# A change to a kernel

A Trainium2 kernel in Tile. Each change is traced through the code before it is run; then its result is given, and at the end why.

## The inputs

The reference program's inputs, by name, type and shape:

~~~text
x: float32 [32, 112, 256]
ctx_1024: float32 [32, 375, 256]
L0_attn_W_qkv: float32 [256, 768]
L0_attn_W_out: float32 [256, 256]
L0_xattn_Wq: float32 [256, 256]
L0_xattn_Wkv: float32 [256, 512]
L0_xattn_Wo: float32 [256, 256]
L0_xattn_rel_bias: float32 [32, 16]
L0_ffn_router_w: float32 [8, 256]
L0_ffn_gate_w: float32 [8, 256, 512]
L0_ffn_gate_b: float32 [8, 512]
L0_ffn_up_w: float32 [8, 256, 512]
L0_ffn_up_b: float32 [8, 512]
L0_ffn_down_w: float32 [8, 512, 256]
L0_ffn_down_b: float32 [8, 256]
~~~

## The kernel

This version passes the check below. Parts that the changes do not touch are left out, as marked.

~~~python
from contextlib import ExitStack
from functools import partial
import numpy as np
import concourse.bass as bass
import concourse.tile as tile
from concourse import mybir
from concourse.masks import make_identity
from concourse._compat import with_exitstack
F32 = mybir.dt.float32
I32 = mybir.dt.int32
AF = mybir.ActivationFunctionType
ALU = mybir.AluOpType
AX = mybir.AxisListType
PSUM = bass.MemoryType.PSUM
DRAM = bass.MemoryType.DRAM
B, S, D = 32, 112, 256
H, DH = 16, 16
K = 375
WINDOW = 64
NBUCKET = 32
E, FF = 8, 512
P = 128
GB = 4
NG = B // GB
GT = GB * S
KC = 125
NKC = K // KC
NC2 = D // P
NFC = FF // P
NREL = S + K - 1
# ... lines 31 to 36 stand in the diff
NPAIR = 14
NHALF = 15
NT = NPAIR + NHALF
NB = 2 * NPAIR + NHALF
TOK = B * S
ROW = D + 1 + E
NONE = E * CAP
IN_ORDER = {mybir.EngineType.PE, mybir.EngineType.DVE, mybir.EngineType.Activation}
FILLS = 28
WROW = NC2 * FF * 2 + NFC * D + 2 * NFC
def _bucket(rel):
    n = abs(rel)
    starts = (12, 16, 23, 32, 46, 64, 91)
    b = n if n < 8 else 8 + sum(n >= s for s in starts)
    return b + (16 if rel > 0 else 0)
def _one_hot_buckets():
    t = np.zeros((NBUCKET, NREL), np.float32)
    for j in range(NREL):
        t[_bucket(K - 1 - j), j] = 1.0
    return t
def _head_parity():
    odd = (np.arange(P) // DH) % 2
# ... lines 59 to 66 left out
    w_out: bass.AP,
    wq: bass.AP,
    wkv: bass.AP,
    wo: bass.AP,
    rel_bias: bass.AP,
    router_t: bass.AP,
    expert_w: bass.AP,
    down_b: bass.AP,
    one_hot: bass.AP,
    parity: bass.AP,
    out: bass.AP,
):
    nc = tc.nc
# ... lines 80 to 89 stand in the diff
    make_identity(nc, ident)
    par = const.tile([P, 2], F32, name="par")
    nc.sync.dma_start(par, parity)
    loose = {}
    def pool_order():
        traced = nc.cur_bb.bb.instructions
        mark, before_these, these, group = traced[-1], [], [], None
        def queue():
            nonlocal mark, before_these, these, group
            k = len(traced)
            while traced[k - 1] is not mark:
                k -= 1
            mark = traced[-1]
            for ins in traced[k:]:
                if ins.engine != mybir.EngineType.Pool:
                    continue
                own = loose.get(ins.name)
                if own is None or own != group:
                    before_these, these, group = these or before_these, [], own
                these.append(ins)
                for other in before_these:
                    tc.add_manual_dep(
                        ins, other.name,
# ... lines 113 to 118 left out
    keep = ctx.enter_context(tc.tile_pool(name="keep", bufs=1))
    small = ctx.enter_context(tc.tile_pool(name="small", bufs=3))
    dram = ctx.enter_context(tc.tile_pool(name="dram", bufs=1, space=DRAM))
    ps_sc = ctx.enter_context(tc.tile_pool(name="ps_sc", bufs=4, space=PSUM))
    ps_tr = ctx.enter_context(tc.tile_pool(name="ps_tr", bufs=2, space=PSUM))
    ps_pj = ctx.enter_context(tc.tile_pool(name="ps_pj", bufs=2, space=PSUM))
    def whole(name, shape, pattern, base=0, channel=0):
        i = keep.tile(shape, I32, tag="whole", name=f"{name}_i")
        nc.gpsimd.iota(i, pattern=pattern, base=base, channel_multiplier=channel)
        f = keep.tile(shape, F32, name=name)
        nc.gpsimd.tensor_copy(f, i)
        return f
    def over(v, shape, axis):
        return v.unsqueeze(axis).to_broadcast(shape)
    def row_of(ap):
        return bass.IndirectOffsetOnAxis(ap=ap, axis=0)
    with ExitStack() as att, ExitStack() as own_att:
        wpool = att.enter_context(tc.tile_pool(name="wpool", bufs=1))
        one = att.enter_context(tc.tile_pool(name="one", bufs=1))
        two = att.enter_context(tc.tile_pool(name="two", bufs=2))
        selfp = own_att.enter_context(tc.tile_pool(name="selfp", bufs=1, side="right"))
        def weight(name, ap, n, pool=wpool):
            t = pool.tile([P, NC2, n], F32, tag=name, name=name)
            nc.sync.dma_start(t, ap.rearrange("(c p) n -> p c n", p=P))
            return t
        w_qkv_sb = weight("w_qkv_sb", w_qkv, 3 * D, selfp)
        w_out_sb = weight("w_out_sb", w_out, D, selfp)
        hot = two.tile([NBUCKET, NREL], F32, tag="ct", name="hot")
        nc.sync.dma_start(hot, one_hot)
        rb = wpool.tile([NBUCKET, H], F32, name="rb")
        nc.sync.dma_start(rb, rel_bias)
        wq_sb = weight("wq_sb", wq, D)
        wkv_sb = weight("wkv_sb", wkv, 2 * D)
        wo_sb = weight("wo_sb", wo, D)
# ... lines 153 to 159 stand in the diff
        wmask = selfp.tile([S, S], F32, name="wmask")
        nc.gpsimd.memset(wmask, 0.0)
        nc.gpsimd.affine_select(
            out=wmask, in_=wmask, compare_op=ALU.is_ge, fill=MASKED,
            base=0, pattern=[[-1, S]], channel_multiplier=1,
        )
        nc.gpsimd.affine_select(
            out=wmask, in_=wmask, compare_op=ALU.is_gt, fill=MASKED,
            base=WINDOW, pattern=[[1, S]], channel_multiplier=-1,
        )
        before = keep.tile([S, E, E], F32, name="before")
        nc.gpsimd.memset(before, 1.0)
        nc.gpsimd.affine_select(
            out=before, in_=before, compare_op=ALU.is_gt, fill=0.0,
            base=0, pattern=[[1, E], [-1, E]], channel_multiplier=0,
        )
        earlier = keep.tile([S, S], F32, name="earlier")
        nc.gpsimd.memset(earlier, 1.0)
        nc.gpsimd.affine_select(
            out=earlier, in_=earlier, compare_op=ALU.is_gt, fill=0.0,
            base=0, pattern=[[1, S]], channel_multiplier=-1,
        )
        ones = keep.tile([S, P], F32, name="ones")
# ... lines 183 to 185 left out
        zeros = wpool.tile([P, ROW], F32, name="zeros")
        nc.gpsimd.memset(zeros, 0.0)
        nc.sync.dma_start(xslots[NONE:NONE + 1, :], zeros[0:1, :])
        for h in range(2):
            nc.sync.dma_start(out[TOK + h * P:TOK + (h + 1) * P, :], zeros[:, :D])
        number = whole("number", [S, B], [[S, B]], channel=1)
        vps = ps_pj.tile([P, 512], F32, tag="pj", name="vps")
        nc.tensor.matmul(vps[:H, :NREL], rb, hot, start=True, stop=True)
        by_rel = two.tile([H, NREL], F32, tag="ct", name="by_rel")
        nc.vector.tensor_copy(by_rel, vps[:H, :NREL])
        by_rel_d = dram.tile([H, NREL], F32, name="by_rel_d")
        nc.sync.dma_start(by_rel_d, by_rel)
        bias = wpool.tile([S, H, K], F32, name="bias")
        nc.sync.dma_start(
            bias,
            bass.AP(
                tensor=by_rel_d.tensor, offset=by_rel_d.offset,
                ap=[[1, S], [NREL, H], [1, K]],
            ),
        )
        all_sent, scored = [], {}
        def follow(ins, others, reason):
            for other in others:
                tc.add_manual_dep(
                    ins, other.name,
                    mybir.DependencyInfo(mybir.DependencyClass.Sync, mybir.DependencyReason.DATA),
                    reason=reason,
                )
        def padded(name, rows, n, pool=wpool):
            t = pool.tile([rows, n, H, 2 * DH], F32, name=name)
            nc.gpsimd.memset(t, 0.0)
            nc.gpsimd.memset(t[:, :, :, DH:DH + 1], 1.0)
            return t
        v_self = padded("v_self", S, GB, selfp)
        v_cross = [padded(f"v_cross{i}", KC, NKC) for i in range(2)]
        normed, self_in, cross_q, keys, turned, avs = {}, {}, {}, {}, {}, {}
        def norm(g, n):
            xg = xs[g]
            st = small.tile([S, GB, nc.vector.BN_STATS_DIM], F32, tag="st", name=f"st{g}_{n}")
# ... lines 225 to 231 stand in the diff
            nc.gpsimd.tensor_scalar(rstd, mv[:, :, 1], EPS, None, op0=ALU.add)
            nc.gpsimd.tensor_tensor(rstd, rstd, neghalf, op=ALU.pow)
            nc.gpsimd.tensor_tensor(shift, mv[:, :, 0], rstd, op=ALU.mult)
            nc.gpsimd.tensor_scalar(shift, shift, -1.0, None, op0=ALU.mult)
            normed[g, n] = xn, rstd, shift
        def scale(g, n, b2):
            xn, rstd, shift = normed[g, n][:3]
            for b in (2 * b2, 2 * b2 + 1):
                nc.scalar.activation(
                    xn[:, b, :D], xs[g][:, b, :], AF.Identity,
                    bias=shift[:, b:b + 1], scale=rstd[:, b:b + 1],
                )
            if b2 == 1:
                normed[g, n] = [xn]
        def norm_t(g, n, c):
            if c == 0:
                normed[g, n].append(keep.tile([P, NC2, GT], F32, tag="xnT", name=f"xnT{g}_{n}"))
            xn, xnT = normed[g, n]
            tp = ps_pj.tile([P, GB, S], F32, tag="pj", name=f"tp{g}_{n}_{c}")
            for b in range(GB):
                nc.tensor.transpose(tp[:, b, :], xn[:, b, c * P:(c + 1) * P], ident[:S, :S])
            nc.scalar.copy(xnT[:, c, :], tp.rearrange("p b s -> p (b s)"))
        def project(ps, w, xT):
            for k in range(NC2):
                nc.tensor.matmul(ps, w[:, k, :], xT[:, k, :], start=(k == 0), stop=(k == NC2 - 1))
        def by_parity(dst, ps):
# ... lines 258 to 275 stand in the diff
            xnT = normed[g, 1][1]
            ps = ps_pj.tile([S, 2, D], F32, tag="pj", name=f"vps{g}_{b2}")
            for i in range(2):
                b = 2 * b2 + i
                for k in range(NC2):
                    nc.tensor.matmul(
                        ps[:, i, :], xnT[:, k, b * S:(b + 1) * S], w_qkv_sb[:, k, 2 * D:3 * D],
                        start=(k == 0), stop=(k == NC2 - 1),
                    )
            nc.scalar.copy(
                v_self[:, 2 * b2:2 * b2 + 2, :, 0:DH],
                ps.rearrange("q i (h d) -> q i h d", d=DH),
            )
        def cross_queries(g, c):
            if c == 0:
                cross_q[g] = two.tile([P, NC2, 2, GT], F32, tag="q_cross", name=f"q_cross{g}")
            ps = ps_pj.tile([P, GT], F32, tag="pj", name=f"q2ps{g}_{c}")
            project(ps, wq_sb[:, :, c * P:(c + 1) * P], normed[g, 2][1])
            by_parity(cross_q[g][:, c], ps)
        def load_context(g, b):
            ct = two.tile([P, NC2, K], F32, tag="ct", name=f"ct{g}_{b}")
            nc.sync.dma_start(ct, ctx_t[g * GB + b].rearrange("(c p) k -> p c k", p=P))
            keys[g, b] = [ct]
        def cross_k(g, b, c):
            if c == 0:
                keys[g, b].append(two.tile([P, NC2, K], F32, tag="kT", name=f"kT{g}_{b}"))
            ct, kT = keys[g, b]
            ps = ps_pj.tile([P, K], F32, tag="pj", name=f"k2ps{g}_{b}_{c}")
            project(ps, wkv_sb[:, :, c * P:(c + 1) * P], ct)
            nc.scalar.copy(kT[:, c, :], ps)
        def cross_v(g, b, js):
            ct = keys[g, b][0]
            ps = ps_pj.tile([KC, len(js), D], F32, tag="pj", name=f"v2ps{g}_{b}_{js[0]}")
            for i, j in enumerate(js):
                for k in range(NC2):
                    nc.tensor.matmul(
                        ps[:, i, :], ct[:, k, j * KC:(j + 1) * KC], wkv_sb[:, k, D:2 * D],
                        start=(k == 0), stop=(k == NC2 - 1),
                    )
            nc.scalar.copy(
# ... lines 316 to 445 stand in the diff
        def choose(g):
            xnT = normed[g, 3][1]
            lg = ps_pj.tile([S, GB, E], F32, tag="pj", name=f"lg{g}")
            for b in range(GB):
                for k in range(2):
                    nc.tensor.matmul(
                        lg[:, b, :], xnT[:, k, b * S:(b + 1) * S], rw_sb[:, k, :],
                        start=(k == 0), stop=(k == NC2 - 1),
                    )
            top = small.tile([S, GB], F32, tag="top", name=f"top{g}")
            pr = small.tile([S, GB, E], F32, tag="pr", name=f"pr{g}")
            nc.vector.tensor_reduce(top, lg, AX.X, ALU.max)
            nc.vector.tensor_tensor(
                pr, lg, top.unsqueeze(2).to_broadcast([S, GB, E]), op=ALU.subtract
            )
            nc.scalar.activation(pr, pr, AF.Exp)
            probs[g] = [pr]
        def rank(g):
            pr = probs[g][0]
            tot = small.tile([S, GB], F32, tag="tot", name=f"tot{g}")
            nc.vector.tensor_reduce(tot, pr, AX.X, ALU.add)
            nc.vector.reciprocal(tot, tot)
            nc.gpsimd.tensor_tensor(
                pr, pr, tot.unsqueeze(2).to_broadcast([S, GB, E]), op=ALU.mult
            )
            mine = pr.unsqueeze(3).to_broadcast(four)
            other = pr.unsqueeze(2).to_broadcast(four)
            gt = small.tile(four, F32, tag="gt", name=f"gt{g}", bufs=1)
            eq = small.tile(four, F32, tag="eq", name=f"eq{g}", bufs=1)
# ... lines 475 to 477 left out
        def front(g):
            pr, gt, eq = probs[g]
            nc.gpsimd.tensor_tensor(
                eq, eq, before.unsqueeze(1).to_broadcast(four), op=ALU.mult
            )
            nc.gpsimd.tensor_tensor(gt, gt, eq, op=ALU.add)
        def gate(g):
            pr, gt, _ = probs.pop(g)
            rank = small.tile([S, GB, E], F32, tag="rank", name=f"rank{g}")
            nc.vector.tensor_reduce(rank, gt, AX.X, ALU.add)
            picks = small.tile([S, 2, GB, E], F32, tag="picks", name=f"picks{g}")
            nc.vector.tensor_scalar(picks[:, 0], rank, 0.5, None, op0=ALU.is_lt)
            nc.vector.tensor_scalar(picks[:, 1], rank, 1.5, None, op0=ALU.is_lt)
            nc.gpsimd.tensor_tensor(pr, pr, picks[:, 1], op=ALU.mult)
            picked[g] = picks
            gates_of[g] = pr
        def weight_gates(g):
            pr = gates_of[g]
            tot2 = small.tile([S, GB], F32, tag="tot", name=f"tot2{g}")
            nc.vector.tensor_reduce(tot2, pr, AX.X, ALU.add)
            nc.vector.tensor_scalar(tot2, tot2, 1e-9, None, op0=ALU.add)
            nc.vector.reciprocal(tot2, tot2)
            xn = normed[g, 3][0]
            gates = xn[:, :, D + 1:]
            nc.gpsimd.tensor_tensor(
                gates, pr, tot2.unsqueeze(2).to_broadcast([S, GB, E]), op=ALU.mult
            )
            nc.gpsimd.tensor_copy(xn[:, :, D], number[:, g * GB:(g + 1) * GB])
            gates_of[g] = gates
        rows_of = {}
        def count(g):
            count = ps_pj.tile([P, 2, GB * E], F32, tag="pj", name=f"count{g}")
# ... lines 510 to 512 left out
            row = small.tile([S, GB, E], F32, tag="row", name=f"row{g}")
            for b in range(GB):
                cols = slice(b * E, (b + 1) * E)
                nc.vector.tensor_tensor(
                    row[:, b, :], count[:S, 0, cols], taken[:S], op=ALU.add
                )
                nc.vector.tensor_tensor(taken, taken, count[:, 1, cols], op=ALU.add)
            rows_of[g] = row
        def address(g):
            row, picks = rows_of[g], picked.pop(g)
            part = small.tile([S, 2, GB, E], F32, tag="part", name=f"part{g}")
            at = small.tile([S, 2, GB], F32, tag="at", name=f"at{g}")
            for k in range(2):
                nc.gpsimd.tensor_tensor(part[:, k], row, picks[:, k], op=ALU.mult)
            nc.gpsimd.tensor_tensor(part[:, 1], part[:, 1], part[:, 0], op=ALU.subtract)
            nc.vector.tensor_reduce(at, part, AX.X, ALU.add)
            to = small.tile([S, 2, GB], I32, tag="to", name=f"to{g}")
            nc.vector.tensor_copy(to, at)
            rows_of[g] = to
        def send(g, b):
            to, xn = rows_of[g], normed[g, 3][0]
            for k in range(2):
                sent = nc.gpsimd.indirect_dma_start(
                    out=xslots, out_offset=bass.IndirectOffsetOnAxis(
                        ap=to[:, k, b:b + 1], axis=0),
                    in_=xn[:, b, :], in_offset=None,
                )
                tc.declare_no_dep(sent.ins, group="sent", reason="rows differ")
                tc.add_to_no_dep_group("sent", sent.ins)
                all_sent.append(sent.ins)
                loose[sent.ins.name] = "sent"
        def blank(i, after):
            n = NONE // FILLS
            part = xslots[i * n:(i + 1) * n, :].rearrange("(p n) d -> p n d", p=P)
# ... lines 547 to 549 left out
        def turn_gates(g):
            gates = gates_of.pop(g)
            tp = ps_pj.tile([E, GB, S], F32, tag="pj", name=f"gtp{g}")
# ... lines 553 to 557 left out
        def down_bias(g):
            gT = turned_gates.pop(g)
            for b2 in range(GB // 2):
                ps = ps_pj.tile([S, 2, D], F32, tag="pj", name=f"dbps{g}_{b2}")
# ... lines 562 to 565 left out
                half = xs[g][:, 2 * b2:2 * b2 + 2, :]
# ... lines 567 to 589 left out
        nc.gpsimd.affine_select(
            out=upto, in_=upto, compare_op=ALU.is_ge, fill=0.0,
            base=0, pattern=[[1, E], [-1, E]], channel_multiplier=0,
        )
        plans = {}
        def tmp(name, shape, **kw):
            return keep.tile(shape, F32, tag=name, name=f"{name}{len(plans)}", **kw)
# ... lines 597 to 603 left out
        def lay_out(which, npair, nhalf, start, have, pairs_of, blocks_of):
            kinds = [(0, npair, slice(0, npair), 2)]
# ... lines 606 to 633 left out
            own, past = tmp("own", [P, nt, E], bufs=2), tmp("past", [P, nt, E])
# ... lines 635 to 652 left out
            weigh_i = keep.tile([P, nt], I32, tag="weigh", name=f"weigh{which}", bufs=2)
# ... lines 654 to 658 left out
            for name in ("shift", "rest"):
                part = tmp("part_of", [P, nt, E])
# ... lines 661 to 669 left out
            there, rows = tmp("there", [P, nb]), tmp("rows", [P, nb])
            for out_, op, v in ((there, ALU.is_lt, "rest"), (rows, ALU.add, "shift")):
                for k, n, tiles_at, m in kinds:
                    at = slice(k * 2 * npair, k * 2 * npair + n * m)
# ... lines 674 to 686 left out
            for k, n, tiles_at, m in kinds:
                at = slice(k * 2 * npair, k * 2 * npair + n * m)
# ... lines 689 to 716 left out
        def fetch(k):
            which, i, first, n = order[k]
# ... lines 719 to 726 left out
            xg = pool_of["early" if early else "work"].tile(
                [P, 2, ROW], F32, tag="xg", name=f"xg{k}", bufs=2 if early else 5
            )
            for h in range(n):
                got = nc.gpsimd.indirect_dma_start(
                    out=xg[:, h, :], out_offset=None, in_=xslots,
                    in_offset=row_of(rows_i[:, first + h:first + h + 1]),
                )
                follow(got.ins, all_sent[:2 * B * EARLY // NG] if which == 0 else all_sent, "rows")
            fetched[k] = w, xg
        def target(k):
            which, i, first, n = order[k]
            aside, own = plans[which][2:4]
# ... lines 740 to 743 left out
            nc.vector.tensor_tensor(
                to[:, :n], xg[:, :n, D], aside[:, first:first + n], op=ALU.add
            )
            nc.vector.tensor_tensor(
                gates[:, :n], xg[:, :n, D + 1:], over(own[:, i], [P, n, E], 1), op=ALU.mult
            )
            nc.vector.tensor_reduce(gate[:, :n], gates[:, :n], AX.X, ALU.add)
            return to, gate
        def turned_in(k):
            n, xg = order[k][3], fetched[k][1]
            tp = ps_tr.tile([P, NC2, 2 * P], F32, tag="tr", name=f"xtp{k}")
            for c in range(NC2):
                for h in range(n):
                    nc.tensor.transpose(
                        tp[:, c, h * P:(h + 1) * P], xg[:, h, c * P:(c + 1) * P], ident
                    )
            xT = pool_of["work"].tile([P, NC2, 2 * P], F32, tag="xT", name=f"xT{k}")
            nc.vector.tensor_copy(xT[:, :, :n * P], tp[:, :, :n * P])
            return xT
        def hidden(k, xT, hid, f):
            st, w = order[k][3] * P, fetched[k][0]
            bias_at = 2 * NC2 * FF + NFC * D
            ps = ps_sc.tile([P, 2, 2 * P], F32, tag="sc", name=f"gu{k}_{f}")
            for m in range(2):
                for c in range(NC2):
                    lo = (m * NC2 + c) * FF + f * P
                    nc.tensor.matmul(
                        ps[:, m, :st], w[:, lo:lo + P], xT[:, c, :st],
                        start=(c == 0), stop=(c == NC2 - 1),
                    )
            sil = pool_of["work"].tile([P, 2 * P], F32, tag="sil", name=f"sil{k}_{f}")
            nc.scalar.activation(
                sil[:, :st], ps[:, 0, :st], AF.Silu, bias=w[:, bias_at + f:bias_at + f + 1]
            )
            nc.vector.scalar_tensor_tensor(
                hid[:, f, :st], ps[:, 1, :st], w[:, bias_at + NFC + f:bias_at + NFC + f + 1],
                sil[:, :st], op0=ALU.add, op1=ALU.mult,
            )
        def down(k, hid, to, gate):
            n, w = order[k][3], fetched.pop(k)[0]
            py = ps_pj.tile([P, 2, D], F32, tag="pj", name=f"py{k}")
            for h in range(n):
                for f in range(NFC):
                    lo = 2 * NC2 * FF + f * D
                    nc.tensor.matmul(
                        py[:, h, :], hid[:, f, h * P:(h + 1) * P], w[:, lo:lo + D],
                        start=(f == 0), stop=(f == NFC - 1),
                    )
            y = pool_of["work"].tile([P, 2, D], F32, tag="y", name=f"y{k}")
            for h in range(n):
                nc.scalar.mul(y[:, h, :], py[:, h, :], gate[:, h:h + 1])
                added = nc.gpsimd.indirect_dma_start(
                    out=out, out_offset=row_of(to[:, h:h + 1]), in_=y[:, h, :], in_offset=None,
                    compute_op=ALU.add,
                )
                loose[added.ins.name] = k
                if h == 1:
                    tc.declare_no_dep(added.ins, last.ins, reason="tokens of one expert differ")
                last = added
        def experts():
            fetch(2)
            xT, pending = turned_in(0), None
            for k in range(len(order)):
# ... lines 807 to 811 left out
                    if f == 1:
                        yield
                to, gate = target(k)
                yield
                if k + 1 < len(order):
                    xT = turned_in(k + 1)
                if pending is not None:
                    down(*pending)
                pending = (k, hid, to, gate)
                if k == len(order) - 2:
                    down(*pending)
                    pending = None
            down(*pending)
# ... lines 825 to 887 stand in the diff
        batches = [(g, b) for g in range(NG) for b in range(GB)]
        for i, gb in enumerate(batches):
            prior = [slot_of["c", *batches[i - 1], s] for s in range(4)] if i else [15, 16, 17, 18]
            put(slot_of["c", *batches[i - 2], 1] if i > 1 else 0, load_context, *gb)
            put(prior[1], cross_k, *gb, 0)
# ... lines 893 to 917 stand in the diff
                part()
                queue_pool()
            planning, tiles = iter(()), iter(())
            for slot in range(min(steps), max(steps) + 1):
                if slot == free_self:
                    own_att.close()
                    pool_of["early"] = ctx.enter_context(
                        tc.tile_pool(name="early", side="right", reuse_waits="tile")
                    )
                if slot == free_all:
                    att.close()
                    for name, bufs in (("wts", 5), ("work", 3)):
                        pool_of[name] = ctx.enter_context(
                            tc.tile_pool(name=name, bufs=bufs, reuse_waits="tile")
                        )
# ... lines 933 to 947 stand in the diff
                for fn in steps.get(slot, []):
                    do(fn)
                    if rest:
                        do(rest.pop(0))
                for part in rest:
                    do(part)
                next(planning, None)
                next(tiles, None)
                queue_pool()
            for _ in planning:
                next(tiles, None)
                queue_pool()
            for _ in tiles:
                queue_pool()
            queue_pool()
def kernel(**inputs):
    import concourse.bacc as _bacc
    from concourse.bass_utils import run_bass_kernel_spmd as _run
    a = {k: np.asarray(v) for k, v in inputs.items()}
    def rows(w):
        n = w.shape[-1]
        return w.reshape(E, -1, P, n).transpose(0, 2, 1, 3).reshape(E * P, -1)
    def by_slot(w):
        return w.reshape(NC2, 4, 2, DH, D).transpose(0, 2, 1, 3, 4).reshape(D, D)
    expert_w = np.concatenate([
        rows(a["L0_ffn_gate_w"]), rows(a["L0_ffn_up_w"]), rows(a["L0_ffn_down_w"]),
        rows(a["L0_ffn_gate_b"][..., None]), rows(a["L0_ffn_up_b"][..., None]),
# ... lines 975 to 991 left out
    arrays, args = {}, []
    for name, v in feeds:
        v = np.ascontiguousarray(v)
        arrays[f"in_{name}_dram"] = v
        args.append(
            nc.dram_tensor(
                f"in_{name}_dram", v.shape, mybir.dt.from_np(v.dtype), kind="ExternalInput"
            ).ap()
        )
    args.append(nc.dram_tensor("out_0_dram", (TOK + 2 * P, D), F32, kind="ExternalOutput").ap())
    with tile.TileContext(nc) as tc:
        decoder_kernel(tc, *args)
    r = _run(nc, [arrays], core_ids=[0])
    return r.results[0]["out_0_dram"][:TOK].reshape(B, S, D)
~~~

## The check

Each version is built for the chip and then run in the instruction-level simulator with its race detector on. The run must end, and the outputs must be finite and agree with the reference within bounds. A version can fail by a data race, a semaphore race, a deadlock, NaN or inf, wrong values, a read of memory that it has not written, or a refusal by the build. The simulator fills memory that was never written with NaN and refuses most reads of bytes that still belong to an earlier tile. Tile gives a tile its slot at its first write; tiles of one tag take their slots in the order in which the code first writes them, while other ready work may be reordered; a deadlock over slots is found when the kernel is built.

## Change 1, to the kernel above

~~~diff
--- before.py
+++ after.py
@@ -31,6 +31,8 @@
 MASKED = -1.0e30
 FAR = 3.0e38
 EPS = 1e-5
+NX = 5
+LAG = 4
 CAP = B * S
 EARLY = 6
 NFIRST = 10
@@ -80,10 +82,11 @@
     const = ctx.enter_context(tc.tile_pool(name="const", bufs=1))
     resid = ctx.enter_context(tc.tile_pool(name="resid", bufs=1))
     slots = ctx.enter_context(tc.tile_pool(name="slots", bufs=1, space=DRAM))
-    xs = [resid.tile([S, GB, D], F32, tag=f"x{g}", name=f"x{g}") for g in range(NG)]
+    xs = {}
     taken = resid.tile([P, E], F32, name="taken")
     xslots = slots.tile([NONE + 1, ROW], F32, name="xslots")
     def load_x(g):
+        xs[g] = resid.tile([S, GB, D], F32, tag="x", name=f"x{g}", bufs=NX)
         nc.sync.dma_start(xs[g], x[g * GB:(g + 1) * GB].rearrange("b s d -> s b d"))
     load_x(0)
     ident = const.tile([P, P], F32, name="ident")
@@ -153,7 +156,7 @@
         rw_sb = weight("rw_sb", router_t, E, keep)
         db_sb = keep.tile([E, D], F32, name="db_sb")
         nc.sync.dma_start(db_sb, down_b)
-        for g in range(1, NG):
+        for g in range(1, NX):
             load_x(g)
         neghalf = keep.tile([S, GB], F32, name="neghalf")
         nc.gpsimd.memset(neghalf, -0.5)
@@ -225,7 +228,8 @@
             mv = small.tile([S, GB, nc.vector.BN_AGGR_DIM], F32, tag="mv", name=f"mv{g}_{n}")
             rstd = small.tile([S, GB], F32, tag="rstd", name=f"rstd{g}_{n}")
             shift = small.tile([S, GB], F32, tag="shift", name=f"shift{g}_{n}")
-            xn = keep.tile([S, GB, ROW], F32, tag="xn", name=f"xn{g}_{n}", bufs=2)
+            tag, width = ("xr", ROW) if n == 3 else ("xn", D)
+            xn = keep.tile([S, GB, width], F32, tag=tag, name=f"xn{g}_{n}")
             for b in range(GB):
                 nc.vector.bn_stats(out=st[:, b, :], in_=xg[:, b, :])
                 nc.vector.bn_aggr(out=mv[:, b, :], in_=st[:, b, :])
@@ -258,18 +262,17 @@
             for p in range(2):
                 nc.scalar.mul(dst[:, p, :], ps, par[:, p:p + 1])
         def self_q(g, c):
-            if c == 0:
-                self_in[g] = (
-                    selfp.tile([P, NC2, GT], F32, tag="q_self", name=f"q_self{g}"),
-                    selfp.tile([P, NC2, 2, GT], F32, tag="k_self", name=f"k_self{g}"),
-                )
+            q = selfp.tile([P, GT], F32, tag=f"q_self{c}", name=f"q_self{g}_{c}")
             ps = ps_pj.tile([P, GT], F32, tag="pj", name=f"qps{g}_{c}")
             project(ps, w_qkv_sb[:, :, c * P:(c + 1) * P], normed[g, 1][1])
-            nc.scalar.mul(self_in[g][0][:, c, :], ps, DH ** -0.5)
+            nc.scalar.mul(q, ps, DH ** -0.5)
+            self_in[g, c] = [q]
         def self_k(g, c):
+            k = selfp.tile([P, 2, GT], F32, tag=f"k_self{c}", name=f"k_self{g}_{c}")
             ps = ps_pj.tile([P, GT], F32, tag="pj", name=f"kps{g}_{c}")
             project(ps, w_qkv_sb[:, :, D + c * P:D + (c + 1) * P], normed[g, 1][1])
-            by_parity(self_in[g][1][:, c], ps)
+            by_parity(k, ps)
+            self_in[g, c].append(k)
         def heads(v):
             return v.rearrange("q (h d) -> q h d", d=DH)
         def self_v(g, b2):
@@ -316,130 +319,143 @@
                 v_cross[b % 2][:, js[0]:js[-1] + 1, :, 0:DH],
                 ps.rearrange("q i (h d) -> q i h d", d=DH),
             )
-        def weights_of(kind, g, b, s):
-            return two.tile([S, 4, K], F32, tag="w", name=f"{kind}w{g}_{b}_{s}", bufs=3)
-        def turned_of(kind, g, b, s):
-            return two.tile([KC, NKC, 4, S], F32, tag="wT", name=f"{kind}wT{g}_{b}_{s}", bufs=3)
-        def self_score(g, b, c):
-            qT, kM = self_in[g]
-            at_b = slice(b * S, (b + 1) * S)
-            sc = [
-                ps_sc.tile([S, 2, S], F32, tag="sc", name=f"ssc{g}_{b}_{c}_{r}") for r in range(4)
-            ]
+        def scores(cross, selfs):
+            name = "_".join(str(v) for part in (cross or (), *selfs) for v in part)
+            w = two.tile([S, 4, K + S], F32, tag="w", name=f"w{name}", bufs=3)
+            low = small.tile([S, 3, 4], F32, tag="low", name=f"low{name}")
+            at = K if cross else 0
+            sc = [ps_sc.tile([S, 512], F32, tag="sc", name=f"sc{name}_{r}") for r in range(4)]
+            if cross:
+                g, b, s = cross
+                c, p = divmod(s, 2)
+                kT, q = keys[g, b][1], cross_q[g]
+                for r in range(4):
+                    rows = slice(32 * r, 32 * r + 32)
+                    scored[cross] = nc.tensor.matmul(
+                        sc[r][:, :K], q[rows, c, p, b * S:(b + 1) * S], kT[rows, c, :],
+                        start=True, stop=True,
+                    ).ins
+            if selfs:
+                g, b, s = selfs[0]
+                c, p = divmod(s, 2)
+                n, at_b = len(selfs), slice(b * S, (b + 1) * S)
+                q, k = self_in[g, c]
+                for r in range(4):
+                    rows = slice(32 * r, 32 * r + 32)
+                    nc.tensor.matmul(
+                        sc[r][:, at:at + n * S].rearrange("q (p k) -> q p k", p=n),
+                        q[rows, at_b], k[rows, p:p + n, at_b], start=True, stop=True,
+                    )
+            spans = []
+            if cross:
+                spans.append((0, K))
+            spans += [(at + i * S, at + (i + 1) * S) for i in range(len(selfs))]
             for r in range(4):
-                rows = slice(32 * r, 32 * r + 32)
-                nc.tensor.matmul(
-                    sc[r], qT[rows, c, at_b], kM[rows, c, :, at_b], start=True, stop=True
-                )
-            w = weights_of("s", g, b, c)
-            w = w[:, :, 0:2 * S].rearrange("q r (p k) -> q r p k", p=2)
-            top = small.tile([S, 4, 2], F32, tag="top_self", name=f"stop{g}_{b}_{c}")
+                for i, (lo, hi) in enumerate(spans):
+                    if cross and i == 0:
+                        c, p = divmod(cross[2], 2)
+                        add = bias[:, 8 * c + 2 * r + p, :]
+                    else:
+                        add = wmask
+                    nc.vector.tensor_tensor_reduce(
+                        out=w[:, r, lo:hi], in0=sc[r][:, lo:hi], in1=add,
+                        scale=-1.0, scalar=FAR, op0=ALU.add, op1=ALU.min,
+                        accum_out=low[:, i, r:r + 1],
+                    )
+            for i, (lo, hi) in enumerate(spans):
+                nc.gpsimd.tensor_tensor(
+                    w[:, :, lo:hi], w[:, :, lo:hi],
+                    low[:, i].unsqueeze(2).to_broadcast([S, 4, hi - lo]), op=ALU.subtract,
+                )
+            return w
+        def weigh(cross, selfs, j, w):
+            n = NKC if cross else 0
+            if j == 0:
+                name = "_".join(str(v) for part in (cross or (), *selfs) for v in part)
+                wT = two.tile([KC, NKC + 1, 4, S], F32, tag="wT", name=f"wT{name}", bufs=3)
+                if cross:
+                    turned["c", *cross] = wT, 0
+                for i, part in enumerate(selfs):
+                    turned["s", *part] = wT, n + i
+            wT, _ = turned[("c", *cross) if cross else ("s", *selfs[0])]
+            lo, m = (j * KC, KC) if j < n else (n * KC + (j - n) * S, S)
+            kind = "c" if j < n else "s"
+            tp = ps_tr.tile([KC, 4, S], F32, tag="tr", name=f"{kind}tr{wT.name}_{j}")
             for r in range(4):
+                nc.tensor.transpose(tp[:m, r, :], w[:, r, lo:lo + m], ident[:S, :S])
+            nc.scalar.activation(wT[:m, j], tp[:m], AF.Exp, scale=-1.0)
+        def average(half, cross, own):
+            sides = [("c", cross)] * bool(cross) + [("s", own)] * bool(own)
+            av = ps_pj.tile(
+                [P, len(sides), 2, S], F32, tag="pj",
+                name="av" + "_".join(f"{k}{g}_{b}_{half}" for k, (g, b) in sides),
+            )
+            if half == 0:
+                out_t = one.tile(
+                    [P, len(sides), 4, S], F32, tag="out_t",
+                    name="out_t" + "_".join(f"{k}{g}_{b}" for k, (g, b) in sides),
+                    bufs=2,
+                )
+                avs[cross, own] = out_t
+            for i, (k, (g, b)) in enumerate(sides):
+                for p in range(2):
+                    wT, first = turned.pop((k, g, b, 2 * half + p))
+                    n = NKC if k == "c" else 1
+                    for j in range(n):
+                        for r in range(4):
+                            h = 8 * half + 2 * r + p
+                            if k == "c":
+                                v, x = v_cross[b % 2][:, j, h, :], wT[:, j, r, :]
+                            else:
+                                v, x = v_self[:, b, h, :], wT[:S, first, r, :]
+                            nc.tensor.matmul(
+                                av[32 * r:32 * r + 32, i, p, :], v, x,
+                                start=(j == 0), stop=(j == n - 1),
+                            )
+            nc.scalar.copy(avs[cross, own][:, :, 2 * half:2 * half + 2, :], av)
+        def divide(cross, own):
+            out_t = avs[cross, own]
+            n = out_t.shape[1]
+            o = one.tile([S, n, H, DH], F32, tag="o", name=f"o{out_t.name}")
+            for i in range(n):
+                tq = ps_pj.tile([S, 4, 4, 2 * DH], F32, tag="pj", name=f"tq{out_t.name}_{i}")
+                for s in range(4):
+                    nc.tensor.transpose(
+                        tq[:, s].rearrange("q r d -> q (r d)"), out_t[:, i, s, :], ident
+                    )
+                tq = tq.rearrange("q s r d -> q (s r) d")
+                tot = small.tile([S, H], F32, tag="tot_av", name=f"tot{out_t.name}_{i}")
+                nc.vector.reciprocal(tot, tq[:, :, DH])
                 nc.vector.tensor_tensor(
-                    w[:, r], sc[r], wmask.unsqueeze(1).to_broadcast([S, 2, S]), op=ALU.add
-                )
-            nc.vector.tensor_reduce(top, w, AX.X, ALU.max)
-            nc.gpsimd.tensor_tensor(
-                w, w, top.unsqueeze(3).to_broadcast([S, 4, 2, S]), op=ALU.subtract
-            )
-            return w
-        def self_weigh(g, b, c, p, w):
-            if p == 0:
-                turned["s", g, b, c] = turned_of("s", g, b, c)
-            tp = ps_tr.tile([S, 4, S], F32, tag="tr", name=f"str{g}_{b}_{c}_{p}")
-            for r in range(4):
-                nc.tensor.transpose(tp[:, r, :], w[:, r, p, :], ident[:S, :S])
-            nc.scalar.activation(turned["s", g, b, c][:S, p], tp, AF.Exp)
-        def self_average(g, b, c):
-            wT = turned.pop(("s", g, b, c))
-            if c == 0:
-                avs[g, 1, b] = selfp.tile(
-                    [P, 4, S], F32, tag="out_t1", name=f"out_t1_{g}_{b}", bufs=2
-                )
-            av = ps_pj.tile([P, 2, S], F32, tag="pj", name=f"sav{g}_{b}_{c}")
-            for p in range(2):
-                for r in range(4):
+                    o[:, i], tq[:, :, 0:DH], tot.unsqueeze(2).to_broadcast([S, H, DH]),
+                    op=ALU.mult,
+                )
+            avs[cross, own] = o
+        def turn(cross, own):
+            o = avs[cross, own]
+            n = o.shape[1]
+            ot = ps_pj.tile([P, n, NC2, S], F32, tag="pj", name=f"ot{o.name}")
+            for i in range(n):
+                flat = o[:, i].rearrange("q h d -> q (h d)")
+                for c in range(NC2):
+                    nc.tensor.transpose(
+                        ot[:, i, c, :], flat[:, c * P:(c + 1) * P], ident[:S, :S]
+                    )
+            oT = one.tile([P, n, NC2, S], F32, tag="oT", name=f"oT{o.name}")
+            nc.scalar.copy(oT, ot)
+            avs[cross, own] = oT
+        def attended(cross, own):
+            oT = avs.pop((cross, own))
+            sides = [(cross, wo_sb)] * bool(cross) + [(own, w_out_sb)] * bool(own)
+            ps = ps_pj.tile([S, len(sides), D], F32, tag="pj", name=f"ops{oT.name}")
+            for i, ((g, b), w) in enumerate(sides):
+                for c in range(NC2):
                     nc.tensor.matmul(
-                        av[32 * r:32 * r + 32, p, :], v_self[:, b, 8 * c + 2 * r + p, :],
-                        wT[:S, p, r, :], start=True, stop=True,
-                    )
-            nc.scalar.copy(avs[g, 1, b][:, 2 * c:2 * c + 2, :], av)
-        def cross_score(g, b, s):
-            c, p = divmod(s, 2)
-            kT = keys[g, b][1]
-            w = weights_of("c", g, b, s)
-            low = small.tile([S, 4], F32, tag="low", name=f"clow{g}_{b}_{s}")
-            sc = [ps_sc.tile([S, K], F32, tag="sc", name=f"csc{g}_{b}_{s}_{r}") for r in range(4)]
-            for r in range(4):
-                rows = slice(32 * r, 32 * r + 32)
-                scored[g, b, s] = nc.tensor.matmul(
-                    sc[r], cross_q[g][rows, c, p, b * S:(b + 1) * S], kT[rows, c, :],
-                    start=True, stop=True,
-                ).ins
-            for r in range(4):
-                nc.vector.tensor_tensor_reduce(
-                    out=w[:, r, :], in0=sc[r], in1=bias[:, 8 * c + 2 * r + p, :],
-                    scale=-1.0, scalar=FAR, op0=ALU.add, op1=ALU.min,
-                    accum_out=low[:, r:r + 1],
-                )
-            nc.gpsimd.tensor_tensor(
-                w, w, low.unsqueeze(2).to_broadcast([S, 4, K]), op=ALU.subtract
-            )
-            return w
-        def cross_weigh(g, b, s, j, w):
-            if j == 0:
-                turned["c", g, b, s] = turned_of("c", g, b, s)
-            tp = ps_tr.tile([KC, 4, S], F32, tag="tr", name=f"ctr{g}_{b}_{s}_{j}")
-            for r in range(4):
-                nc.tensor.transpose(tp[:, r, :], w[:, r, j * KC:(j + 1) * KC], ident[:S, :S])
-            nc.scalar.activation(turned["c", g, b, s][:, j], tp, AF.Exp, scale=-1.0)
-        def cross_average(g, b, half):
-            v = v_cross[b % 2]
-            if half == 0:
-                avs[g, 2, b] = one.tile([P, 4, S], F32, tag="out_t2", name=f"out_t2_{g}_{b}")
-            av = ps_pj.tile([P, 2, S], F32, tag="pj", name=f"cav{g}_{b}_{half}")
-            for p in range(2):
-                wT = turned.pop(("c", g, b, 2 * half + p))
-                for j in range(NKC):
-                    for r in range(4):
-                        nc.tensor.matmul(
-                            av[32 * r:32 * r + 32, p, :], v[:, j, 8 * half + 2 * r + p, :],
-                            wT[:, j, r, :], start=(j == 0), stop=(j == NKC - 1),
-                        )
-            nc.scalar.copy(avs[g, 2, b][:, 2 * half:2 * half + 2, :], av)
-        def divide(g, n, b):
-            out_t = avs[g, n, b]
-            tq = ps_pj.tile([S, 4, 4, 2 * DH], F32, tag="pj", name=f"tq{g}_{n}_{b}")
-            for s in range(4):
-                nc.tensor.transpose(
-                    tq[:, s].rearrange("q r d -> q (r d)"), out_t[:, s, :], ident
-                )
-            tq = tq.rearrange("q s r d -> q (s r) d")
-            tot = small.tile([S, H], F32, tag="tot_av", name=f"tot{g}_{n}_{b}")
-            pool = selfp if n == 1 else one
-            o = pool.tile([S, H, DH], F32, tag=f"o{n}", name=f"o{g}_{n}_{b}")
-            nc.vector.reciprocal(tot, tq[:, :, DH])
-            nc.vector.tensor_tensor(
-                o, tq[:, :, 0:DH], tot.unsqueeze(2).to_broadcast([S, H, DH]), op=ALU.mult
-            )
-            avs[g, n, b] = o
-        def turn(g, n, b):
-            o = avs[g, n, b].rearrange("q h d -> q (h d)")
-            ot = ps_pj.tile([P, NC2, S], F32, tag="pj", name=f"ot{g}_{n}_{b}")
-            for c in range(NC2):
-                nc.tensor.transpose(ot[:, c, :], o[:, c * P:(c + 1) * P], ident[:S, :S])
-            pool = selfp if n == 1 else one
-            oT = pool.tile([P, NC2, S], F32, tag=f"oT{n}", name=f"oT{g}_{n}_{b}")
-            nc.scalar.copy(oT, ot)
-            avs[g, n, b] = oT
-        def attended(g, n, b):
-            oT, w = avs.pop((g, n, b)), (w_out_sb, wo_sb)[n - 1]
-            ps = ps_pj.tile([S, D], F32, tag="pj", name=f"ops{g}_{n}_{b}")
-            for c in range(NC2):
-                nc.tensor.matmul(
-                    ps, oT[:, c, :], w[:, c, :], start=(c == 0), stop=(c == NC2 - 1)
-                )
-            nc.vector.tensor_tensor(xs[g][:, b, :], xs[g][:, b, :], ps, op=ALU.add)
+                        ps[:, i, :], oT[:, i, c, :], w[:, c, :],
+                        start=(c == 0), stop=(c == NC2 - 1),
+                    )
+            for i, ((g, b), w) in enumerate(sides):
+                nc.vector.tensor_tensor(xs[g][:, b, :], xs[g][:, b, :], ps[:, i, :], op=ALU.add)
         gates_of, picked = {}, {}
         probs = {}
         four = [S, GB, E, E]
@@ -825,63 +841,62 @@
         steps, averages, items = {}, {}, {}
         def put(slot, fn, *args):
             steps.setdefault(slot, []).append(partial(fn, *args))
-        def put_average(slot, fn, *args):
-            averages.setdefault(slot, []).append(partial(fn, *args))
-        def finish(slot, g, n, b):
-            for i, fn in ((0, divide), (2, turn), (3, attended)):
-                put(slot + i, fn, g, n, b)
         def put_norm(norm_at, norm_t_at, g, n):
             put(norm_at, norm, g, n)
             for c in range(NC2):
-                put(norm_at + 1 + c, scale, g, n, c)
+                put(norm_at + 1, scale, g, n, c)
+            for c in range(NC2):
                 put(norm_t_at, norm_t, g, n, c)
-        def put_self_inputs(g, norm_at, norm_t_at, q_at, k_at, v_at):
+        def put_self_inputs(g, norm_at, norm_t_at, at, v_at):
             put_norm(norm_at, norm_t_at, g, 1)
             for c in range(NC2):
-                put(q_at, self_q, g, c)
-                put(k_at, self_k, g, c)
-                put(v_at + c, self_v, g, c)
+                put(at[c], self_q, g, c)
+                put(at[c], self_k, g, c)
+                put(v_at[c], self_v, g, c)
         def put_queries(g, norm_at, norm_t_at, q_at):
             put_norm(norm_at, norm_t_at, g, 2)
             for c in range(NC2):
                 put(q_at + c, cross_queries, g, c)
-        def put_route(g, norm_at):
-            put_norm(norm_at, norm_at + 3, g, 3)
+        def put_route(g, norm_at, norm_t_at):
+            put_norm(norm_at, norm_t_at, g, 3)
             for i, fn in enumerate((choose, rank, front, gate, weight_gates, count, address)):
-                put(norm_at + 4 + i, fn, g)
+                put(norm_t_at + 1 + i, fn, g)
             for b in range(GB):
-                put(norm_at + 11 + b, send, g, b)
-            put(norm_at + 10, turn_gates, g)
-            put(norm_at + 12, down_bias, g)
+                put(norm_t_at + 8 + b, send, g, b)
+            put(norm_t_at + 7, turn_gates, g)
+            put(norm_t_at + 9, down_bias, g)
         lead = 20
         slot_of = {}
-        def place(slot, it):
-            items[slot] = it
-            slot_of[it] = slot
+        def place(slot, kind, *parts):
+            cross, selfs = items.get(slot, (None, []))
+            if kind == "c":
+                cross = parts[0]
+            else:
+                selfs = list(parts)
+            items[slot] = cross, selfs
+            for part in parts:
+                slot_of[kind, *part] = slot
+        base = {g: lead + g * 4 * GB for g in range(NG + 1)}
         for b in range(GB):
             for c in range(NC2):
-                place(2 * b + c, ("s", 0, b, c))
-                place(9 + 2 * b + c, ("s", 1, b, c))
-        base, slot = {}, lead
-        for g in range(NG):
-            base[g] = slot
-            for b in range(GB):
-                for s in range(4):
-                    place(slot, ("c", g, b, s))
-                    slot += 1
-                    if s % 2 and g + 2 < NG:
-                        place(slot, ("s", g + 2, b, s // 2))
-                        slot += 1
-        base[NG] = slot
-        for g in range(NG):
-            for b in range(GB):
-                finish(slot_of["s", g, b, 1] + 4, g, 1, b)
-                finish(slot_of["c", g, b, 3] + 4, g, 2, b)
-        for g in range(NG):
-            for b in range(GB):
-                for i in range(2):
-                    put_average(slot_of["s", g, b, i] + 3, self_average, g, b, i)
-                    put_average(slot_of["c", g, b, 2 * i + 1] + 3, cross_average, g, b, i)
+                for g, first in ((0, 0), (1, 9)):
+                    place(first + 2 * b + c, "s", (g, b, 2 * c), (g, b, 2 * c + 1))
+            for s in range(4):
+                for g in range(NG):
+                    place(base[g] + 4 * b + s, "c", (g, b, s))
+                for g in range(2, NG):
+                    place(base[g - 2] + LAG + 4 * b + s, "s", (g, b, s))
+        for half in range(2):
+            for kind in "cs":
+                for g in range(NG):
+                    for b in range(GB):
+                        slot = slot_of[kind, g, b, 2 * half + 1] + 3
+                        averages.setdefault((slot, half), {})[kind] = g, b
+        for (slot, half), sides in averages.items():
+            if half == 1:
+                both = sides.get("c"), sides.get("s")
+                for i, fn in ((1, divide), (3, turn), (4, attended)):
+                    put(slot + i, fn, *both)
         for i in range(FILLS):
             after = divmod(i // 4, GB) + (i % 4,)
             put(slot_of["c", *after], blank, i, after)
@@ -893,25 +908,27 @@
             put(prior[2], cross_k, *gb, 1)
             put(prior[3], cross_v, *gb, (0, 1))
             put(slot_of["c", *gb, 0], cross_v, *gb, (2,))
-        put_self_inputs(0, -5, -2, -2, -1, -1)
-        put_self_inputs(1, 0, 5, 7, 8, 10)
-        put_self_inputs(2, 12, 20, 20, 21, 22)
+        put_self_inputs(0, -5, -2, (-1, -1), (-1, 0))
+        put_self_inputs(1, 0, 5, (7, 8), (10, 11))
         put_queries(0, 14, 17, 18)
         for g in range(NG):
             if g:
-                put_route(g - 1, base[g] + 10)
+                put_route(g - 1, base[g] + 7, base[g] + 9)
             if g + 1 < NG:
-                put_queries(g + 1, base[g] + 6, base[g] + 9, base[g] + 10)
-            if g + 3 < NG:
-                end = base[g + 1]
-                put_self_inputs(g + 3, end - 6, end - 3, end, end + 1, end + 2)
-        put_route(NG - 1, base[NG] + 6)
-        free_self, free_all = base[NG - 2] + 7, base[NG] + 7
+                put_queries(g + 1, base[g] + 11, base[g] + 13, base[g] + 14)
+            if g + 2 < NG:
+                put_self_inputs(
+                    g + 2, base[g] - 2, base[g] + 1, (base[g] + 2, base[g] + LAG),
+                    (base[g] + 6, base[g] + 7),
+                )
+            if g >= NX:
+                put(base[g - NX + 1] + 22, load_x, g)
+        put_route(NG - 1, base[NG] + 6, base[NG] + 9)
+        free_self, free_all = base[NG - 2] + LAG + 7, base[NG] + 7
         plan_at = {base[EARLY + 1] + 4: first_plan, base[NG] + 16: later_plan}
         for k in range(2):
             put(base[EARLY + 1] + 12 + k, fetch, k)
         made = {}
-        kinds = {"s": (self_score, self_weigh, 2), "c": (cross_score, cross_weigh, NKC)}
         with tc.manual_schedule(engines=IN_ORDER):
             queue_pool = pool_order()
             def do(part):
@@ -933,15 +950,18 @@
                     tiles = experts()
                 if slot in plan_at:
                     planning = plan_at[slot]()
-                if (it := items.get(slot)) is not None:
-                    made[it] = kinds[it[0]][0](*it[1:])
+                if slot in items:
+                    made[slot] = scores(*items[slot])
                 parts = []
-                if (it := items.get(slot - 2)) is not None:
-                    _, weigh, n = kinds[it[0]]
-                    parts = [partial(weigh, *it[1:], j, made[it]) for j in range(n)]
+                if slot - 2 in items:
+                    cross, selfs = items[slot - 2]
+                    w = made.pop(slot - 2)
+                    n = NKC * bool(cross) + len(selfs)
+                    parts = [partial(weigh, cross, selfs, j, w) for j in range(n)]
                 queue_pool()
-                for fn in averages.get(slot, []):
-                    do(fn)
+                for half in range(2):
+                    if sides := averages.get((slot, half)):
+                        do(partial(average, half, sides.get("c"), sides.get("s")))
                 for part in parts[:2]:
                     do(part)
                 rest = parts[2:]
~~~

### Trace

1. The diff, in order.
   - Constants `NX = 5`, `LAG = 4`. `xs` becomes a dict over one tag `x` with five slots. The first loads cover groups 0 to 4.
   - `norm`: `xn` (width D) and `xr` (width ROW), one slot each, replace two `xn` slots.
   - `self_q`/`self_k`: tags `q_self0/1` and `k_self0/1`, one slot each.
   - `scores`, `weigh`, `average`, `divide`, `turn`, `attended`: cross and self work share tiles `w`, `wT`, `sc`, `av`, `out_t`, `o`, `oT`.
   - The timetable: 16 slots per group, self work LAG later, late `load_x`, new free points and averages.

2. The x ring. `put(base[g - NX + 1] + 22, load_x, g)` with base[g] = 20 + 16g: load_x(5) at 58, (6) at 74, (7) at 90. Is the old holder finished? Group 0 is routed from `put_route(0, base[1]+7, base[1]+9)`, and `down_bias` sits at norm_t_at + 9 = 54, before 58. For load_x(7), group 2's `down_bias` is at 86, before 90. The first reader norm(5,1) is at base[3]-2 = 66, and norm(7,1) at 98. The ring closes.

3. One `xn` slot. `scale` writes it and `norm_t` reads it. Intervals: -4..-2, 1..5, 15..17, then for each g base-1..base+1 and base+12..base+13. At g=0 these are 19..21 and 32..33, then 35..37. None overlap. `xr`: scale at base+8, last send at base+20, next scale at base+24. The last route scales at base[8]+7 after a send at base[8]+4. No cycle forms.

4. One `xnT` slot. Self: written base+1, read +2, +4, +6, +7. Route: written +9, `choose` +10. Queries: written +13, read +14, +15. The next is at +17. Early: -2 read to 0; 5 read to 11; 17 read to 19; then 21. Clear.

5. q/k tiles. Does group g+2 overwrite group g+1's? Self (g+1,3,1) scores at base[g]+1 and `q_self0` is written at +2. (g+1,3,3) scores at +3 and `q_self1` is written at +4. First reads are at +4 and +6, after the writes. Early: q_self0 last read 6, rewritten 7; q_self1 7, then 8. In one slot `self_q` precedes `self_k`, so `self_in[g, c].append(k)` finds its list.

6. `v_self` is one tile, so program order decides its values. Group 0's b=3 half 1 is averaged at 10; group 1's b2=1 is written at 11. In the steady state the old b=3 is averaged at base+6, and averages run before steps. b2=0 is written at +6 (batches 0 and 1, last averaged earlier), b2=1 at +7, first read +8. Values hold.

7. `scores`. Cross fills 0..375 and self 375..487 of a [S,512] bank. The self matmul's start clears has_written bits over the zone but not data (the Trainium skill's PSUM page), and the cross result is complete after one matmul, so nothing is lost. Do two row tiles meet in one bank? Each `sc[r]` takes only rows 32r from both sides, so each bank sees one row tile. The self-only pair uses 0..112 and 112..224, p=0, n=2. `low[:, i]` is written for each span before Pool subtracts it, and Pool sees only SBUF operands.

8. Sign. Out is -(score+mask); min over it, subtract, then `AF.Exp, scale=-1.0` gives exp(score-max). Masked entries are near +1e30, below FAR 3e38, and yield zero. The diagonal stays unmasked, so no empty row arises.

9. `weigh`. Cross plus self: j=3, lo=375, m=112, `wT[:112, 3]`, matching `n + i` = 3. Self-only: lo 0 and 112, indices 0 and 1. `average` reads `wT[:S, first]` for self and j 0..2 for cross. w ring: items t, t+1, t+2 live at slot t+2, and item t's parts finish in that slot. wT: even t is written t+2 and averaged t+4, before that slot's new weigh. Three slots suffice.

10. Pairing. LAG is four, so self s and cross s share parity and half; both halves use the same (cross, own) key. `av` is 2*2*112*4 = 1792 bytes and `tq` 2048, one bank each. In a quadrant of `av` each (i,p) group finishes its j loop before the next starts.

11. Single `o` slot early: batch 0 turns at slot 7 and batch 1 divides at 7. Which comes first? Half-1 entries are iterated with b ascending, so turn(b0) is put before divide(b1). `oT`: written 7, read 8, rewritten 9. `out_t`: batch b+1 starts at 2b+5 while b is divided then; two slots. Later o divides at T+7, turns T+9, next T+11.

12. Residual order. Group 0's last attended is at 14 and norm(0,2) at 14, put afterwards. Later self: attended base+26, norm +27. Cross: base[g+1]+6, norm +7. For group 7 both are at base[8]+6, attended put first.

13. Free points. Self's last attended reads `w_out_sb` at base[6]+10; the close is at +11. The last cross attended is base[8]+6; the close is at +7. First plan at base[7]+4: count(5) ran at base[6]+15, and fetch(0) at base[7]+12 needs the finished plan before count(6) at base[7]+15. The fetched prefix is 48 sends, all issued by base[7]+4.

14. Space. resid falls 12288 bytes, keep 160, and selfp loses 3584+1024+896 = 5504. The sum while selfp lives is +96. After selfp closes, the left side is 5600 larger beside `early`. The plan tiles and the early weight tile are in left-out lines, so the total cannot be formed; some doubt remains.

15. `wT.name` and `out_t.name` need a name attribute on a tile; the printed lines neither show nor deny it. PSUM stays at 4+2+2 = 8 banks.

16. Weighing: no slot cycle, stale read or misordered value was found. The riskiest new access is the self matmul into the bank holding cross scores, closed by `sc[r][:, at:at + n * S]` with `at = K` on the same row tile. SBUF space in the early phase is the main residue. The forecast is that it passes.

Verdict before the run: it passes the check (chance of passing: 80 in 100).

### Result

The version passed the check. It also gave the right result on a Trainium2 chip.

## Why change 1 passed

A near version deadlocked:

~~~text
DeadlockException: Deadlock detected!
Tile x5_4555 (needed by I-4556, InstDMACopy from kernel.py::90) is waiting for a slot of tag 'x' of pool 'resid' (bufs=5); all of that tag's slots are held by x0_65, x1_121, x2_123, x3_125, x4_127.
Tile ct0_2_1317 (needed by I-1318, InstDMACopy from kernel.py::300) is waiting for a slot of tag 'ct' of pool 'two' (bufs=2); all of that tag's slots are held by ct0_0_306, ct0_1_308.
Tile out_ts0_2_607 (needed by I-616, InstTensorCopy from kernel.py::414) is waiting for a slot of tag 'out_t' of pool 'one' (bufs=1); all of that tag's slots are held by out_ts0_1_498.
[cut]
~~~

From that version to this one:

~~~diff
--- before.py
+++ after.py
@@ -395,4 +395,5 @@
                     [P, len(sides), 4, S], F32, tag="out_t",
                     name="out_t" + "_".join(f"{k}{g}_{b}" for k, (g, b) in sides),
+                    bufs=2,
                 )
                 avs[cross, own] = out_t
~~~

The tight place is `out_t` at slot 7. Half 0 of batch 2 is averaged there (item slot 4, plus 3). `average` runs before the steps, and batch 1's `out_t` is read only by `divide` in slot 7's steps. Two tiles are therefore live, and `bufs=2` covers them.

With one slot, the Activation copy into `out_ts0_2` must wait for `out_ts0_1`, as the message says. The rest of the cycle is likely, read from the code. The steps put `turn` of batch 0 before `divide` of batch 1. `av` and `ot` take both `pj` slots, and both are emptied by Activation copies queued at or behind the blocked one. `divide` then cannot get `tq`, so its transposes never release `out_ts0_1`.

Slot 5 escapes the cycle because `divide` of batch 0 comes first in its steps and takes the second `pj` slot. That matches the message naming batch 2 rather than batch 1.

The waits of `x5` and `ct0_2` are likely consequences: their holders' readers are traced behind the stall. The deciding rule is slot release under in-order engines, from `IN_ORDER` in the code and the message. The near version never became a program. The passing version also ran correctly on the chip.

The trace in hindsight. The forecast was right. Step 11 came nearest: it found batch b+1 starting at 2b+5 while b is divided, and `turn` put before `divide`, but it closed with "two slots". It did not follow the blocked Activation copy into the two `pj` slots, and step 16 named another access as riskiest. Step 14 left the SBUF total open because of left-out lines, and step 15 left `wT.name` open; the successful build settles both for this version.

To carry over. When shared attention tiles are given a new timetable, check whether the next tile's first write is traced before the old tile's last read. If it is, follow the in-order engine that would block, through the PSUM slots that the reader needs.
